# A change to a kernel

A Trainium2 kernel in Tile for eight cores. Each change is traced through the code before it is run; then its result is given, and at the end why.

## The inputs

From the reference program:

~~~python
kernel_name = 'mk_macaron_d1_jaxref_r4_72aa84'
~~~

The reference program's inputs, by name, type and shape, before any split over the cores:

~~~text
L0_attn_x: bfloat16 [8, 512, 512]
L0_attn_W_q: bfloat16 [512, 512]
L0_attn_W_k: bfloat16 [512, 128]
L0_attn_W_v: bfloat16 [512, 128]
L0_attn_W_o: bfloat16 [512, 512]
L0_ffn_w_gate: bfloat16 [512, 2048]
L0_ffn_w_up: bfloat16 [512, 2048]
L0_ffn_w_down: bfloat16 [2048, 512]
~~~

## The kernel

This version passes the check below.

~~~python
import numpy as np
import concourse.bass as bass
from concourse import mybir
BF = mybir.dt.bfloat16
F16 = mybir.dt.float16
F32 = mybir.dt.float32
I16 = mybir.dt.int16
U16 = mybir.dt.uint16
Alu = mybir.AluOpType
Act = mybir.ActivationFunctionType
AX = mybir.AxisListType.X
D, S, I = 512, 512, 2048
EPS = 1e-5
def input_shard_spec():
    return {"L0_attn_x": (("core_a", "core_b", "hbm"), None, None)}
def _tables():
    half = 16
    freqs = 1.0 / 10000.0 ** (np.arange(half, dtype=np.float32) / half)
    ang = np.arange(S, dtype=np.float32)[:, None] * freqs[None, :]
    cos, sin = np.cos(ang).astype(np.float32), np.sin(ang).astype(np.float32)
    c = np.zeros((32, S), np.float32)
    s = np.zeros((32, S), np.float32)
    c[0::2], c[1::2] = cos.T, cos.T
    s[0::2], s[1::2] = -sin.T, sin.T
    swap = np.zeros((128, 128), np.float32)
    for i in range(128):
        swap[i, i ^ 1] = 1.0
    r = np.float32(32.0 ** -0.25)
    return np.tile(c, (4, 1)) * r, np.tile(s, (4, 1)) * r, swap, np.eye(128, dtype=np.float32)
def kernel(tc, ins, outs):
    nc = tc.nc
    x_in = ins["L0_attn_x"]
    out = outs[0]
    V, A, G, PE = nc.vector, nc.scalar, nc.gpsimd, nc.tensor
    const = tc.sbuf_pool(name="const", bufs=1)
    work = tc.sbuf_pool(name="work", bufs=2)
    psum = tc.psum_pool(name="psum", bufs=1)
    with const as cp, work as wp, psum as pp, tc.manual_schedule():
        xb = [cp.tile([128, D], BF, name=f"xb{t}") for t in range(4)]
        xr = x_in[0].rearrange("(t p) d -> t p d", p=128)
        ctab, stab, swapm, eye = _tables()
        ident = cp.tile([128, 128], F16, name="ident")
        swp = cp.tile([128, 128], F16, name="swp")
        cos_t = cp.tile([128, S], F16, name="cos_t")
        sin_t = cp.tile([128, S], F16, name="sin_t")
        wg = [cp.tile([128, 4, 512], BF, name=f"wg{b}") for b in range(4)]
        wu = [cp.tile([128, 4, 512], BF, name=f"wu{b}") for b in range(4)]
        wd = [cp.tile([128, 4, 512], BF, name=f"wd{b}") for b in range(4)]
        wq = cp.tile([128, 4, 512], BF, name="wq")
        wk = cp.tile([128, 4, 128], BF, name="wk")
        wv = cp.tile([128, 4, 128], BF, name="wv")
        wo = cp.tile([128, 4, 512], BF, name="wo")
        gr = ins["L0_ffn_w_gate"].rearrange("(k p) i -> p k i", p=128)
        ur = ins["L0_ffn_w_up"].rearrange("(k p) i -> p k i", p=128)
        dr = ins["L0_ffn_w_down"].rearrange("(b p j) h -> b p j h", p=128, j=4)
        def ld_g(e, b):
            e.dma_start(out=wg[b][:], in_=gr[:, :, b * 512:(b + 1) * 512])
        def ld_u(e, b):
            e.dma_start(out=wu[b][:], in_=ur[:, :, b * 512:(b + 1) * 512])
        def ld_d(e, b):
            e.dma_start(out=wd[b][:], in_=dr[b])
        def ld_w(e, dst, name):
            e.dma_start(out=dst[:], in_=ins[name].rearrange("(k p) i -> p k i", p=128))
        sy, sc = nc.sync, nc.scalar
        sy.dma_start(out=xb[0][:], in_=xr[0])
        sc.dma_start(out=xb[1][:], in_=xr[1])
        G.dma_start(out=ident[:], in_=nc.inline_tensor(eye, name="eye_c")[:, :])
        ld_g(sy, 0)
        ld_u(sc, 0)
        sy.dma_start(out=xb[2][:], in_=xr[2])
        sy.dma_start(out=xb[3][:], in_=xr[3])
        ld_g(sy, 1)
        ld_u(sy, 1)
        ld_d(sy, 0)
        ld_g(sy, 2)
        ld_u(sy, 2)
        ld_d(sy, 1)
        ld_g(sy, 3)
        ld_u(sy, 3)
        ld_d(sy, 2)
        ld_d(sy, 3)
        ld_w(sy, wk, "L0_attn_W_k")
        ld_w(sy, wq, "L0_attn_W_q")
        ld_w(sy, wv, "L0_attn_W_v")
        ld_w(sy, wo, "L0_attn_W_o")
        G.dma_start(out=swp[:], in_=nc.inline_tensor(swapm, name="swap_c")[:, :])
        G.dma_start(out=cos_t[:], in_=nc.inline_tensor(ctab, name="cos_c")[:, :])
        G.dma_start(out=sin_t[:], in_=nc.inline_tensor(stab, name="sin_c")[:, :])
        nhalf = cp.tile([128, 1], F32, name="nhalf")
        G.memset(nhalf[:], -0.5)
        warm = cp.tile([128, 1], F32, name="warm")
        A.activation(warm[:], nhalf[:], Act.Silu)
        vv = cp.tile([128, 4, 4, 33], F16, name="vv")
        G.memset(vv[:], 1.0)
        turn = [0]
        def bank(tag="sa"):
            return pp.tile([128, 512], F32, name=tag, tag=tag, bufs=4 if tag == "sa" else 2)
        def bank2():
            turn[0] = (turn[0] + 1) % 3
            tag = "sb" if turn[0] == 0 else "sa"
            return [bank(tag), bank(tag)]
        def acc_tile(i, shape):
            return pp.tile(shape, F32, name=f"acc{i}", tag=f"acc{i}", bufs=1)
        def ln_stats(src):
            st = wp.tile([128, 6], F32, name="bnst", tag="bnst", bufs=3)
            V.bn_stats(st[:], src)
            return src, st
        def ln_rstd(sv):
            src, st = sv
            mv = wp.tile([128, 2], F32, name="bnmv", tag="bnmv", bufs=3)
            rs = wp.tile([128, 2], F32, name="bnrs", tag="bnrs", bufs=3)
            V.bn_aggr(mv[:], st[:])
            V.tensor_scalar(rs[:, 0:1], mv[:, 1:2], EPS, None, Alu.add)
            G.tensor_tensor(rs[:, 1:2], rs[:, 0:1], nhalf[:], Alu.pow)
            return src, mv, rs
        def ln_norm(sv):
            src, mv, rs = sv
            xn = wp.tile([128, D], F16, name="xn", tag="xn", bufs=3)
            V.tensor_scalar(xn[:], src, mv[:, 0:1], rs[:, 1:2], Alu.subtract, Alu.mult)
            return xn
        def ln_a(*srcs):
            sv = [ln_stats(x) for x in srcs]
            sv = [ln_rstd(x) for x in sv]
            return [ln_norm(x) for x in sv]
        def t_tile():
            return pp.tile([128, 4, 128], F16, name="tp", tag="sa", bufs=4)
        def ln_b(xn, dstT, t):
            tp = t_tile()
            for k in range(4):
                PE.transpose(tp[:, k, :], xn[:, k * 128:(k + 1) * 128], ident[:])
            A.copy(dstT[:, :, t * 128:(t + 1) * 128], tp[:])
        class Ffn:
            def __init__(self, xT, c0, n, tanh=False):
                self.xT, self.c0, self.n, self.tanh = xT, c0, n, tanh
                self.s, self.hs = {}, {}
            def mm(self, ps, w, b, j0, js):
                n = self.n
                lw = w[b][:].rearrange("p k (c j) -> p k j c", j=4)
                for j in js:
                    for k in range(4):
                        PE.matmul(ps[:, j * n:(j + 1) * n], lhsT=lw[:, k, j0 + j, :],
                                  rhs=self.xT[:, k, self.c0:self.c0 + n], start=(k == 0), stop=(k == 3))
            def gu(self, b):
                n, J = self.n, 512 // self.n
                s16 = wp.tile([128, 4, n], F16, name="s16", tag="s16", bufs=3)
                u16 = wp.tile([128, 4, n], F16, name="u16", tag="u16", bufs=2)
                for j0 in range(0, 4, J):
                    gp, up = bank2()
                    self.mm(gp, wg, b, j0, range(J))
                    A.activation(s16[:, j0:j0 + J, :], gp[:].rearrange("p (j n) -> p j n", j=J), Act.Silu)
                    self.mm(up, wu, b, j0, range(J))
                    A.copy(u16[:, j0:j0 + J, :], up[:].rearrange("p (j n) -> p j n", j=J))
                self.s[b] = s16, u16
            def gu_steps(self, b):
                n = self.n
                s16 = wp.tile([128, 4, n], F16, name="s16", tag="s16", bufs=3)
                u16 = wp.tile([128, 4, n], F16, name="u16", tag="u16", bufs=2)
                t16 = wp.tile([128, 4, n], F16, name="t16", tag="t16", bufs=1)
                g16 = wp.tile([128, 4, n], F16, name="g16", tag="g16", bufs=1)
                self.s[b] = s16, u16
                gp = bank("sb")
                gv = gp[:].rearrange("p (j n) -> p j n", j=4)
                self.mm(gp, wg, b, 0, (0, 1))
                yield
                self.mm(gp, wg, b, 0, (2, 3))
                A.activation(t16[:], gv, Act.Tanh, scale=0.5)
                A.copy(g16[:], gv)
                G.tensor_tensor(t16[:], t16[:], g16[:], Alu.mult)
                G.tensor_tensor(t16[:], t16[:], g16[:], Alu.add)
                yield
                up = bank("sb")
                self.mm(up, wu, b, 0, (0, 1))
                yield
                self.mm(up, wu, b, 0, (2, 3))
                A.copy(u16[:], up[:].rearrange("p (j n) -> p j n", j=4))
                G.tensor_tensor(s16[:], t16[:], u16[:], Alu.mult)
                yield
            def sp(self, b, hmul=None):
                for _ in self.sp_steps(b, hmul):
                    pass
            def sp_steps(self, b, hmul=None):
                n = self.n
                s16, u16 = self.s.pop(b)
                if self.tanh:
                    h = s16
                else:
                    h = wp.tile([128, 4, n], F16, name="h", tag="h", bufs=2)
                    V.tensor_tensor(h[:], s16[:], u16[:], Alu.mult)
                ab = wp.tile([128, 7, n], F16, name="ab", tag="ab", bufs=2)
                V.tensor_single_scalar(ab[:, 0:4, :].bitcast(U16), h[:].bitcast(U16), 0x7FFF, Alu.bitwise_and)
                V.tensor_scalar(ab[:, 4:7, :].bitcast(I16), ab[:, 0:3, :].bitcast(I16), 1, None, Alu.add)
                yield
                mx = wp.tile([128, 2, 2, n], F16, name="mx", tag="mx", bufs=1)
                V.tensor_tensor(mx[:, 0], ab[:, 2:5:2, :], ab[:, 3:6:2, :], Alu.max)
                V.tensor_tensor(mx[:, 1], ab[:, 2:5:2, :], ab[:, 3:6:2, :], Alu.min)
                yield
                th = wp.tile([128, 2, 2, n], F16, name="th", tag="th", bufs=1)
                a0 = ab[:, 1:5, :]
                pr = bass.AP(a0.tensor, a0.offset, [list(a0.ap[0]), [2 * n, 2], [3 * n, 2], [1, n]])
                def bc(i):
                    return mx[:, i].unsqueeze(2).to_broadcast([128, 2, 2, n])
                V.tensor_tensor(th[:], pr, bc(0), Alu.min)
                yield
                V.tensor_tensor(th[:], th[:], bc(1), Alu.max)
                mk = wp.tile([128, 4, n], F16, name="mk", tag="mk", bufs=2)
                V.tensor_tensor(mk[:], ab[:, 0:4, :], th[:].rearrange("p a b n -> p (a b) n"), Alu.is_ge)
                hs = wp.tile([128, 4, n], F16, name="hs", tag="hs", bufs=4)
                (hmul or G).tensor_tensor(hs[:], mk[:], h[:], Alu.mult)
                self.hs[b] = hs
                yield
            def dn(self, b, accs):
                hs = self.hs.pop(b)
                for tt, acc in enumerate(accs):
                    for j in range(4):
                        PE.matmul(acc[:], lhsT=hs[:, j, tt * 128:(tt + 1) * 128], rhs=wd[b][:, j, :],
                                  start=(b == 0 and j == 0), stop=(b == 3 and j == 3))
        x1 = [cp.tile([128, D], F32, name=f"x1_{t}") for t in range(4)]
        x2 = [cp.tile([128, D], F32, name=f"x2_{t}") for t in range(4)]
        xT1 = cp.tile([128, 4, S], F16, name="xT1")
        xT2 = cp.tile([128, 4, S], F16, name="xT2")
        xT3 = xT1
        qT = [cp.tile([128, S], F16, name=f"qT{m}") for m in range(4)]
        kT = cp.tile([128, S], F16, name="kT")
        def rope_proj(dst, lw, c0):
            n = 256
            ps = bank()
            for k in range(4):
                PE.matmul(ps[:, 0:n], lhsT=lw(k), rhs=xT2[:, k, c0:c0 + n], start=(k == 0), stop=(k == 3))
            q16 = wp.tile([128, n], F16, name="q16", tag="q16", bufs=3)
            A.copy(q16[:], ps[:, 0:n])
            return q16, dst, c0
        def rope_fin(st):
            q16, dst, c0 = st
            n = 256
            ps = bank("sb")
            PE.matmul(ps[:, 0:n], lhsT=swp[:], rhs=q16[:], start=True, stop=True)
            t1 = wp.tile([128, n], F16, name="t1", tag="t1", bufs=2)
            t2 = wp.tile([128, n], F16, name="t2", tag="t2", bufs=2)
            G.tensor_tensor(t1[:], q16[:], cos_t[:, c0:c0 + n], Alu.mult)
            V.tensor_tensor(t2[:], ps[:, 0:n], sin_t[:, c0:c0 + n], Alu.mult)
            V.tensor_tensor(dst[:, c0:c0 + n], t1[:], t2[:], Alu.add)
        def qkv(half):
            c0 = half * 256
            prev = rope_proj(kT, lambda k: wk[:, k, :], c0)
            for m in range(4):
                cur = rope_proj(qT[m], lambda k: wq[:, k, m * 128:(m + 1) * 128], c0)
                rope_fin(prev)
                prev = cur
            for i in range(2):
                t = 2 * half + i
                ps = bank()
                for k in range(4):
                    PE.matmul(ps[:, 0:128], lhsT=xT2[:, k, t * 128:(t + 1) * 128], rhs=wv[:, k, :], start=(k == 0), stop=(k == 3))
                A.copy(vv[:, t, :, 0:32], ps[:, 0:128].rearrange("p (g d) -> p g d", g=4))
            rope_fin(prev)
        def two():
            return [acc_tile(i, [128, 512]) for i in range(2)]
        def emit1(t0, acc):
            for i in range(2):
                V.scalar_tensor_tensor(x1[t0 + i][:], acc[i][:], 0.5, xb[t0 + i][:], Alu.mult, Alu.add)
            return ln_a(x1[t0][:], x1[t0 + 1][:])
        fa, fb = Ffn(xT1, 0, 256), Ffn(xT1, 256, 256)
        xn = ln_a(xb[0][:], xb[1][:])
        for t in range(2):
            ln_b(xn[t], xT1, t)
        fa.gu(0)
        xn = ln_a(xb[2][:], xb[3][:])
        fa.sp(0)
        for t in range(2):
            ln_b(xn[t], xT1, 2 + t)
        fa.gu(1)
        fa.sp(1)
        fa.gu(2)
        acc = two()
        fa.dn(0, acc)
        fa.sp(2)
        fa.gu(3)
        fa.dn(1, acc)
        fa.sp(3)
        fb.gu(0)
        fa.dn(2, acc)
        fb.sp(0)
        fb.gu(1)
        fa.dn(3, acc)
        xn = emit1(0, acc)
        fb.sp(1)
        fb.gu(2)
        acc = two()
        fb.dn(0, acc)
        fb.sp(2)
        fb.gu(3)
        A.activation(warm[:], nhalf[:], Act.Exp)
        for t in range(2):
            ln_b(xn[t], xT2, t)
        fb.sp(3, V)
        qkv(0)
        fb.dn(1, acc)
        fb.dn(2, acc)
        fb.dn(3, acc)
        xn = emit1(2, acc)
        for t in range(2):
            ln_b(xn[t], xT2, 2 + t)
        qkv(1)
        pend, av, o16 = {}, {}, {}
        cur = {}
        def score(t, m, g):
            if g == 0:
                cur["p"] = wp.tile([128, 4, 512], F16, name="p16", tag="p16", bufs=3)
                cur["n"] = wp.tile([128, 4], F32, name="nm", tag="nm", bufs=4)
            p16, nm = cur["p"], cur["n"]
            ps = bank()
            PE.matmul(ps[:], lhsT=qT[m][32 * g:32 * g + 32, t * 128:(t + 1) * 128],
                      rhs=kT[32 * g:32 * g + 32, :], start=True, stop=True)
            V.tensor_reduce(nm[:, g:g + 1], ps[:], AX, Alu.max, negate=True)
            A.activation(p16[:, g, :], ps[:], Act.Exp, bias=nm[:, g:g + 1])
            if g == 3:
                pT = wp.tile([128, 16, 128], F16, name="pT", tag="pT", bufs=4)
                nc.sync.dma_start_transpose(pT[:], p16[:].rearrange("p g k -> p (g k)"))
                pend[t, m] = pT
        def av_steps(t, m):
            if m == 0:
                o16[t] = wp.tile([128, 16, 32], F16, name="o16", tag="o16", bufs=2)
            if m % 2 == 0:
                av[0] = acc_tile(1, [128, 8, 33])
            a = av[0]
            pT = pend.pop((t, m))
            for g in range(4):
                for kt in range(4):
                    PE.matmul(a[:, 4 * (m % 2) + g, :], lhsT=pT[:, 4 * g + kt, :], rhs=vv[:, kt, g, :],
                              start=(kt == 0), stop=(kt == 3))
                if g < 3:
                    yield
            if m % 2 == 1:
                rc = wp.tile([128, 8], F32, name="rc", tag="rc", bufs=2)
                V.reciprocal(rc[:], a[:, :, 32])
                V.tensor_tensor(o16[t][:, 4 * m - 4:4 * m + 4, :], a[:, :, 0:32],
                                rc[:].unsqueeze(2).to_broadcast([128, 8, 32]), Alu.mult)
            yield
        def fin_steps(t):
            yield
            tp = t_tile()
            of = o16.pop(t)[:].rearrange("p h d -> p (h d)")
            for k in range(4):
                PE.transpose(tp[:, k, :], of[:, k * 128:(k + 1) * 128], ident[:])
            oT = wp.tile([128, 4, 128], F16, name="oT", tag="oT", bufs=2)
            A.copy(oT[:], tp[:])
            yield
            yield
            ps = bank()
            for k in range(4):
                PE.matmul(ps[:], lhsT=oT[:, k, :], rhs=wo[:, k, :], start=(k == 0), stop=(k == 3))
            yield
            V.tensor_tensor(x2[t][:], ps[:], x1[t][:], Alu.add)
            sv = ln_stats(x2[t][:])
            yield
            sv = ln_rstd(sv)
            yield
            xn = ln_norm(sv)
            yield
            ln_b(xn, xT3, t)
            yield
        yb = xb
        every = [cp.tile([128, 8, D], BF, name=f"every{t}") for t in range(4)]
        f2 = [Ffn(xT3, t * 128, 128, tanh=(t < 2)) for t in range(4)]
        acc2 = {}
        def emit2(t):
            V.scalar_tensor_tensor(yb[t][:], acc2[t][:], 0.25 if f2[t].tanh else 0.5, x2[t][:], Alu.mult, Alu.add)
        def fdn(t, b):
            if b == 0:
                acc2[t] = acc_tile(1 if t == 3 else 0, [128, 512])
            f2[t].dn(b, [acc2[t]])
            if b == 3:
                emit2(t)
        LAG = 3
        u = 0
        ready = -1
        def un(fn, i, *a):
            if 0 <= i < 16:
                return fn(f2[i // 4], i % 4, *a)
        def un_gu(i):
            un(lambda f, b: f.gu(b), i)
        def un_sp(i, eng=None):
            un(lambda f, b: f.sp(b, eng), i)
        def un_dn(i):
            if 0 <= i < 16:
                fdn(i // 4, i % 4)
        live = []
        def dn_steps(i):
            t, b = divmod(i, 4)
            if b == 0:
                acc2[t] = acc_tile(0, [128, 512])
            hs = f2[t].hs.pop(b)
            for j in range(4):
                PE.matmul(acc2[t][:], lhsT=hs[:, j, :], rhs=wd[b][:, j, :],
                          start=(b == 0 and j == 0), stop=(b == 3 and j == 3))
                if j < 3:
                    yield
            yield
            if b == 3:
                emit2(t)
            yield
        for s in range(17):
            if 9 <= s:
                live.append(f2[(s - 9) // 4].gu_steps((s - 9) % 4))
            if 11 <= s:
                live.append(f2[(s - 11) // 4].sp_steps((s - 11) % 4))
            if s >= LAG:
                live.append(av_steps((s - LAG) // 4, (s - LAG) % 4))
            if s >= 13:
                live.append(dn_steps(s - 13))
            if s >= 7 and s % 4 == 3:
                live.append(fin_steps((s - 7) // 4))
            for sub in range(4):
                if s < 16:
                    score(s // 4, s % 4, sub)
                for g in list(live):
                    if next(g, 0) == 0:
                        live.remove(g)
        u = 8
        A.activation(warm[:], nhalf[:], Act.Silu)
        assert u == 8
        orr = out.rearrange("r (t p) d -> t p r d", p=128)
        with tc.collective(replica_groups=[list(range(8))], shared_outs=[e[:] for e in every], sems=4) as cc:
            incs = {}
            def send(t):
                incs[t] = cc.remote_dma_broadcast_einops(every[t][:], yb[t][:], remote_sem=cc.sems[t], repeat="R p f -> S p R f")
            def recv(t):
                cc.wait_inc(cc.sems[t], incs[t], acquire=[every[t][:]])
                nc.sync.dma_start(out=orr[t], in_=every[t][:])
            un_sp(6)
            live.append(av_steps(3, 2))
            def drain():
                while live:
                    for g in list(live):
                        if next(g, 0) == 0:
                            live.remove(g)
            drain()
            un_gu(8)
            un_sp(7)
            un_dn(4)
            un_dn(5)
            live.append(av_steps(3, 3))
            drain()
            live.append(fin_steps(3))
            u = 9
            while u < 18:
                for _ in range(3):
                    for g in list(live):
                        if next(g, 0) == 0:
                            live.remove(g)
                if u == 12:
                    drain()
                un_gu(u)
                if u == 9:
                    un_dn(6)
                un_dn(u - 2)
                un_sp(u - 1 if u == 9 else -1, V)
                un_sp(u, V)
                if u == 11:
                    send(0)
                    send(1)
                if u == 14:
                    recv(0)
                    recv(1)
                    send(2)
                u += 1
            send(3)
            recv(2)
            recv(3)
~~~

## The check

Each version is built for the chip and then run in the instruction-level simulator with its race detector on. The run must end, and the outputs must be finite and agree with the reference within bounds. A version can fail by a data race, a semaphore race, a deadlock, NaN or inf, wrong values, a read of memory that it has not written, or a refusal by the build. The simulator fills memory that was never written with NaN and refuses most reads of bytes that still belong to an earlier tile. Tile gives a tile its slot at its first write; tiles of one tag take their slots in the order in which the code first writes them, while other ready work may be reordered; a deadlock over slots is found when the kernel is built.

## Change 1, to the kernel above

~~~diff
--- before.py
+++ after.py
@@ -155,25 +155,29 @@
                 n = self.n
                 s16 = wp.tile([128, 4, n], F16, name="s16", tag="s16", bufs=3)
                 u16 = wp.tile([128, 4, n], F16, name="u16", tag="u16", bufs=2)
-                t16 = wp.tile([128, 4, n], F16, name="t16", tag="t16", bufs=1)
-                g16 = wp.tile([128, 4, n], F16, name="g16", tag="g16", bufs=1)
                 self.s[b] = s16, u16
                 gp = bank("sb")
                 gv = gp[:].rearrange("p (j n) -> p j n", j=4)
                 self.mm(gp, wg, b, 0, (0, 1))
                 yield
                 self.mm(gp, wg, b, 0, (2, 3))
-                A.activation(t16[:], gv, Act.Tanh, scale=0.5)
-                A.copy(g16[:], gv)
-                G.tensor_tensor(t16[:], t16[:], g16[:], Alu.mult)
-                G.tensor_tensor(t16[:], t16[:], g16[:], Alu.add)
+                if self.tanh:
+                    t16 = wp.tile([128, 4, n], F16, name="t16", tag="t16", bufs=1)
+                    g16 = wp.tile([128, 4, n], F16, name="g16", tag="g16", bufs=1)
+                    A.activation(t16[:], gv, Act.Tanh, scale=0.5)
+                    A.copy(g16[:], gv)
+                    G.tensor_tensor(t16[:], t16[:], g16[:], Alu.mult)
+                    G.tensor_tensor(t16[:], t16[:], g16[:], Alu.add)
+                else:
+                    A.activation(s16[:], gv, Act.Silu)
                 yield
                 up = bank("sb")
                 self.mm(up, wu, b, 0, (0, 1))
                 yield
                 self.mm(up, wu, b, 0, (2, 3))
                 A.copy(u16[:], up[:].rearrange("p (j n) -> p j n", j=4))
-                G.tensor_tensor(s16[:], t16[:], u16[:], Alu.mult)
+                if self.tanh:
+                    G.tensor_tensor(s16[:], t16[:], u16[:], Alu.mult)
                 yield
             def sp(self, b, hmul=None):
                 for _ in self.sp_steps(b, hmul):
@@ -220,7 +224,9 @@
         xT2 = cp.tile([128, 4, S], F16, name="xT2")
         xT3 = xT1
         qT = [cp.tile([128, S], F16, name=f"qT{m}") for m in range(4)]
-        kT = cp.tile([128, S], F16, name="kT")
+        kz = [cp.tile([128, S], F16, name=f"kz{g}") for g in range(4)]
+        for g in range(4):
+            G.memset(kz[g][:], 0.0)
         def rope_proj(dst, lw, c0):
             n = 256
             ps = bank()
@@ -238,10 +244,15 @@
             t2 = wp.tile([128, n], F16, name="t2", tag="t2", bufs=2)
             G.tensor_tensor(t1[:], q16[:], cos_t[:, c0:c0 + n], Alu.mult)
             V.tensor_tensor(t2[:], ps[:, 0:n], sin_t[:, c0:c0 + n], Alu.mult)
-            V.tensor_tensor(dst[:, c0:c0 + n], t1[:], t2[:], Alu.add)
+            if dst is None:
+                for g in range(4):
+                    r = slice(32 * g, 32 * g + 32)
+                    V.tensor_tensor(kz[g][r, c0:c0 + n], t1[r, :], t2[r, :], Alu.add)
+            else:
+                V.tensor_tensor(dst[:, c0:c0 + n], t1[:], t2[:], Alu.add)
         def qkv(half):
             c0 = half * 256
-            prev = rope_proj(kT, lambda k: wk[:, k, :], c0)
+            prev = rope_proj(None, lambda k: wk[:, k, :], c0)
             for m in range(4):
                 cur = rope_proj(qT[m], lambda k: wq[:, k, m * 128:(m + 1) * 128], c0)
                 rope_fin(prev)
@@ -290,11 +301,11 @@
         fb.sp(2)
         fb.gu(3)
         A.activation(warm[:], nhalf[:], Act.Exp)
+        fb.dn(1, acc)
         for t in range(2):
             ln_b(xn[t], xT2, t)
         fb.sp(3, V)
         qkv(0)
-        fb.dn(1, acc)
         fb.dn(2, acc)
         fb.dn(3, acc)
         xn = emit1(2, acc)
@@ -309,8 +320,7 @@
                 cur["n"] = wp.tile([128, 4], F32, name="nm", tag="nm", bufs=4)
             p16, nm = cur["p"], cur["n"]
             ps = bank()
-            PE.matmul(ps[:], lhsT=qT[m][32 * g:32 * g + 32, t * 128:(t + 1) * 128],
-                      rhs=kT[32 * g:32 * g + 32, :], start=True, stop=True)
+            PE.matmul(ps[:], lhsT=qT[m][:, t * 128:(t + 1) * 128], rhs=kz[g][:], start=True, stop=True)
             V.tensor_reduce(nm[:, g:g + 1], ps[:], AX, Alu.max, negate=True)
             A.activation(p16[:, g, :], ps[:], Act.Exp, bias=nm[:, g:g + 1])
             if g == 3:
@@ -372,18 +382,6 @@
             if b == 3:
                 emit2(t)
         LAG = 3
-        u = 0
-        ready = -1
-        def un(fn, i, *a):
-            if 0 <= i < 16:
-                return fn(f2[i // 4], i % 4, *a)
-        def un_gu(i):
-            un(lambda f, b: f.gu(b), i)
-        def un_sp(i, eng=None):
-            un(lambda f, b: f.sp(b, eng), i)
-        def un_dn(i):
-            if 0 <= i < 16:
-                fdn(i // 4, i % 4)
         live = []
         def dn_steps(i):
             t, b = divmod(i, 4)
@@ -399,16 +397,19 @@
             if b == 3:
                 emit2(t)
             yield
-        for s in range(17):
-            if 9 <= s:
-                live.append(f2[(s - 9) // 4].gu_steps((s - 9) % 4))
-            if 11 <= s:
-                live.append(f2[(s - 11) // 4].sp_steps((s - 11) % 4))
-            if s >= LAG:
+        def run_step(s):
+            u = s - 9
+            if 0 <= u < 16:
+                live.append(f2[u // 4].gu_steps(u % 4))
+            for i, lag in ((u - 2, True), (u - 1, False)):
+                if 0 <= i < 16 and f2[i // 4].tanh == lag:
+                    live.append(f2[i // 4].sp_steps(i % 4, None if lag else V))
+            if LAG <= s < 16 + LAG:
                 live.append(av_steps((s - LAG) // 4, (s - LAG) % 4))
-            if s >= 13:
-                live.append(dn_steps(s - 13))
-            if s >= 7 and s % 4 == 3:
+            for i, lag in ((u - 4, True), (u - 2, False)):
+                if 0 <= i < 16 and f2[i // 4].tanh == lag:
+                    live.append(dn_steps(i))
+            if s >= 7 and s % 4 == 3 and s < 20:
                 live.append(fin_steps((s - 7) // 4))
             for sub in range(4):
                 if s < 16:
@@ -416,9 +417,9 @@
                 for g in list(live):
                     if next(g, 0) == 0:
                         live.remove(g)
-        u = 8
+        for s in range(17):
+            run_step(s)
         A.activation(warm[:], nhalf[:], Act.Silu)
-        assert u == 8
         orr = out.rearrange("r (t p) d -> t p r d", p=128)
         with tc.collective(replica_groups=[list(range(8))], shared_outs=[e[:] for e in every], sems=4) as cc:
             incs = {}
@@ -427,43 +428,18 @@
             def recv(t):
                 cc.wait_inc(cc.sems[t], incs[t], acquire=[every[t][:]])
                 nc.sync.dma_start(out=orr[t], in_=every[t][:])
-            un_sp(6)
-            live.append(av_steps(3, 2))
-            def drain():
-                while live:
-                    for g in list(live):
-                        if next(g, 0) == 0:
-                            live.remove(g)
-            drain()
-            un_gu(8)
-            un_sp(7)
-            un_dn(4)
-            un_dn(5)
-            live.append(av_steps(3, 3))
-            drain()
-            live.append(fin_steps(3))
-            u = 9
-            while u < 18:
-                for _ in range(3):
-                    for g in list(live):
-                        if next(g, 0) == 0:
-                            live.remove(g)
-                if u == 12:
-                    drain()
-                un_gu(u)
-                if u == 9:
-                    un_dn(6)
-                un_dn(u - 2)
-                un_sp(u - 1 if u == 9 else -1, V)
-                un_sp(u, V)
-                if u == 11:
+            s = 17
+            while s < 24 or live:
+                run_step(s)
+                if s == 18:
                     send(0)
+                if s == 21:
                     send(1)
-                if u == 14:
                     recv(0)
+                if s == 23:
+                    send(2)
                     recv(1)
-                    send(2)
-                u += 1
+                s += 1
             send(3)
             recv(2)
             recv(3)
~~~

### Trace

1. The hunks in order.
- `gu_steps`: tiles with `tanh` false now apply Silu straight from `gv` into `s16`. `t16`/`g16` exist only on the tanh path.
- `kT` becomes four zeroed tiles `kz[g]`, each [128, 512] F16.
- `rope_fin` with `dst is None` writes four 32-row slices; `qkv` passes None.
- `fb.dn(1, acc)` moves ahead of `ln_b` and `qkv(0)`.
- `score` contracts over 128 rows instead of 32.
- The `un_*` helpers go. `run_step(s)` serves every step, with two lags chosen by `tanh`.
- The tail inside the collective becomes `run_step` from s=17, and sends and receives move. Tags touched include mx, th, ab, mk, hs, h, s16, u16, sa, sb, acc0, acc1.

2. Is `kz` fully written before `score` reads it? `G.memset(kz[g][:], 0.0)` covers all 128 rows. `V.tensor_tensor(kz[g][r, c0:c0 + n], t1[r, :], t2[r, :], Alu.add)` then fills rows 32g..32g+31 for c0=0 and c0=256. Both inputs and the output start in quadrant g, so the Trainium skill's warning about two SBUF inputs in different quadrants does not apply. Tile tracks the memset-to-write order on the same tile.

3. Value of the score: rows outside r in `kz[g]` are 0.0, so the 128-row product adds finite qT values times zero. The result is the 32-row dot product of before. The shape is lhsT [128,128], rhs [128,512], output 512 fp32, which is one bank.

4. Space grows by 3072 bytes per partition, and the kernel is large. In bytes, with 32-byte padding:
- const: xb 4096, ident+swp 512, cos+sin 2048, wg/wu/wd 49152, wq+wk+wv+wo 10240, nhalf+warm 64, vv 1056, x1+x2 16384, xT1+xT2 8192, qT 4096, kz 4096, every 32768. Sum 132704.
- work: bn tiles 288, xn 3072, s16 6144, u16 4096, t16+g16 2048, h 4096, ab 7168, mx 2048, th 2048, mk 4096, hs 8192, q16 1536, t1+t2 2048, p16 12288, nm 128, pT 16384, o16 2048, rc 64, oT 2048. Sum 79840.
- Total 212544. The Trainium skill gives about 208 KiB usable on trn2, 224 less 16 for descriptors, which is 212992. It fits by a few hundred bytes, with little room for any hidden constant.
- PSUM: sa 4 + sb 2 + acc0 + acc1 = 8 banks, unchanged.

5. Moved `fb.dn(1, acc)`: hs[1] comes from `fb.sp(1)`, earlier. acc was started by `fb.dn(0, acc)`; b=1 has neither start nor stop. The group order 0,1,2,3 is kept.

6. Generator timing: each step gives four `next` calls. `gu_steps` finishes `s16` and `u16` in its fourth; `sp_steps` sets `hs` in its fourth; `dn_steps` does j=0..3 in four, and `emit2` in the fifth, which is sub 0 of the following step.
- i=0: gu s=9, sp s=11, dn s=13.
- i=7: gu s=16, sp s=18, dn s=20.
- i=8: gu s=17, sp s=18, dn s=19.
- i=15: gu s=24, sp s=25, dn s=26, emit s=27. `live` is non-empty after s=24 because a finished generator lingers one sub, so the loop continues to the end.
Every pop follows its set.

7. `fin_steps(3)` starts at s=19 (`s < 20`), after `av_steps(3,3)` normalised at s=18 sub 3. Its eighth `next` runs `ln_b` at s=20 sub 3, and gu(12) begins at s=21. xT3 is written before it is read.

8. Sends: emit2(0) is at s=17 and `send(0)` after s=18. emit2(1) is at s=21 sub 0 and `send(1)` after it. emit2(2) is at s=23 sub 0 and `send(2)` after it. `send(3)` follows the loop. Each `recv(t)` follows its `send(t)` on every core and uses its own `cc.sems[t]`, so no increments mix.

9. Does the lag change overfill a tag? At s=18 both sp7 and sp8 are live. In sub 1, sp7 writes `mx` and then sp8 writes its `mx`, with bufs=1. sp7's readers of `mx` are in subs 2 and 3, later in the code. The same holds for `th`. Likewise dn8 first writes a new acc0 at s=19, while tile 1's group runs through dn7 at s=20 and emits at s=21. In strict code order, V (for mx) and PE (for acc0) would each wait on work behind them.

10. Testing that against the stated slot rule: only first writes within a tag keep code order, and other ready work may move. mx7 precedes mx8 and th7 precedes th8. The rest of sp7 needs th7, mk7 and hs7, each ahead of tile 8's in its tag, so it can finish and free `mx`. hs7 needs a slot freed by dn3. For acc0, dn6 and dn7 need only hs6 and hs7; emit2(1) needs only x2[1]. None waits on dn8. hs10 needs hs6 freed by dn6, and hs12 needs hs8 freed by dn8, so no cycle closes. What remains open is whether `tc.manual_schedule()` restricts reordering; its body is not printed.

11. Other tags. s16 at s=18: 7 and 8 are live and 9 takes the third slot, 6 having been freed at s=17. u16 has two slots and each is read one step after writing. pT and acc1 see no change. `ab`, `mk` and `h` have two each, enough for sp7 and sp8.

12. Arithmetic: the tanh path gives (tanh+1)·g·u, twice silu(g)·u, and `emit2` uses 0.25. The Silu path multiplies `s16*u16` in `sp_steps` and uses 0.5. gu(8) at s=17 is the first Silu tile, and `self.tanh` agrees with `emit2` for every t.

13. Weighing: values, reads and semaphores close. Two risks remain. One is the overlap on `mx`, `th` and acc0, which would be a deadlock if code order were rigid, but which has no cycle under the stated rule that other ready work may be reordered. The other is the margin of a few hundred bytes. The riskiest new access is dn8's first write of acc0; it is closed by `emit2(1)` depending on nothing of tile 2. The forecast is a pass, with deadlock as the main alternative.

Verdict before the run: it passes the check (chance of passing: 60 in 100).

### Result

The version deadlocked.

~~~text
concourse.bass_interp.DeadlockException: Deadlock detected!
Tile mx_2225 (needed by I-2226, InstTensorTensor from kernel.py::198) is waiting for a slot of tag 'mx' (without tag= or offset=, a tile's tag is its name) of pool 'work' (bufs=1); all of that tag's slots are held by mx_2222.
If the tiles on a line above must be live at the same time, raise bufs= for their tag or give some of them another tag.
Core 0, ins I-2227, InstTensorTensor from kernel.py::199 deadlocked waiting for instruction I-2226, InstTensorTensor from kernel.py::198 to start in instruction I-2227
Core 0, ins I-2243, InstTensorTensor from kernel.py::206 deadlocked waiting for instruction I-2227, InstTensorTensor from kernel.py::199 to start in instruction I-2243
Core 0, ins I-2245, InstTensorTensor from kernel.py::206 deadlocked waiting for instruction I-2226, InstTensorTensor from kernel.py::198 to complete in instruction I-2245
Core 0, ins I-2245, InstTensorTensor from kernel.py::206 deadlocked waiting for instruction I-2243, InstTensorTensor from kernel.py::206 to start in instruction I-2245
Core 0, ins I-2260, InstTensorTensor from kernel.py::208 deadlocked waiting for instruction I-2243, InstTensorTensor from kernel.py::206 to complete in instruction I-2260
Core 0, ins I-2260, InstTensorTensor from kernel.py::208 deadlocked waiting for instruction I-2245, InstTensorTensor from kernel.py::206 to start in instruction I-2260
Core 0, ins I-2262, InstTensorTensor from kernel.py::210 deadlocked waiting for instruction I-2260, InstTensorTensor from kernel.py::208 to complete in instruction I-2262
Core 0, ins I-2264, InstTensorTensor from kernel.py::212 deadlocked waiting for instruction I-2262, InstTensorTensor from kernel.py::210 to complete in instruction I-2264
Core 0, ins I-2265, InstTensorTensor from concourse/kern
~~~

## Trying a fix

Step 9 found it: I-2226 is sp8's first `mx` write, `mx_2225`; `mx_2222` is sp7's tile. The message shows sp7's reader I-2243 waiting for I-2227 to start, so V keeps code order. Step 9's `acc0` overlap on PE needs mending too.

~~~diff
--- before.py
+++ after.py
@@ -387,5 +387,5 @@
             t, b = divmod(i, 4)
             if b == 0:
-                acc2[t] = acc_tile(0, [128, 512])
+                acc2[t] = acc_tile(1 if t == 2 else 0, [128, 512])
             hs = f2[t].hs.pop(b)
             for j in range(4):
@@ -404,5 +404,8 @@
             for i, lag in ((u - 2, True), (u - 1, False)):
                 if 0 <= i < 16 and f2[i // 4].tanh == lag:
-                    live.append(f2[i // 4].sp_steps(i % 4, None if lag else V))
+                    if i == 7:
+                        f2[1].sp(3)
+                    else:
+                        live.append(f2[i // 4].sp_steps(i % 4, None if lag else V))
             if LAG <= s < 16 + LAG:
                 live.append(av_steps((s - LAG) // 4, (s - LAG) % 4))
~~~

At s=18 `f2[1].sp(3)` emits every reader of sp7's `mx` and `th` before sp8 starts. Tile 2 accumulates in `acc1`, whose last attention reader stands at s=18, before dn8 at s=19; tile 3 takes `acc0` at s=23, after emit2(1) at s=21. No space is added. Any fault behind the deadlock remains the risk, so a pass is likely but not certain. Chance of passing: 86 in 100.

The patched version passed the check.

The run confirms that both edits together build and pass; the patched version was not run on a chip. The patch cures the fault. It gives up the step-by-step interleaving of sp7 with the other generators at s=18, and keeps both lags. Neither edit ran alone, so the `acc_tile(1 if t == 2 else 0` line is not proven necessary by a run, though the order on PE calls for it.

## Why change 1 failed

The deciding rule is that the Vector queue here runs in code order, so a first write that waits for a slot also holds every Vector instruction behind it. The likely source is the printed `tc.manual_schedule()`.

Before the change, each `sp_steps` ran alone: either `sp` ran it straight through, or one was appended per step and reached its fourth yield in sub 3. For acc0, `un_dn(7)` and its `emit2(1)` stood at u=9, before dn8 at u=10.

On a chip. The build stops while the instructions are being ordered, so no program exists and nothing reaches a chip.

The trace in hindsight. Step 10 dismissed what step 9 had found. It leaned on "other ready work may move" to let sp7's reader pass sp8's blocked write on the same Vector queue, and left `tc.manual_schedule()` open. That `with` item is printed, and "may" promises nothing.

Step 9's second case was dropped the same way in step 10, and step 13 repeats the error when it calls dn8's first write closed by `emit2(1)`. dn8's first acc0 write at s=19 precedes dn7's matmuls at s=20 and `emit2(1)` at s=21. In code order that would also block; no run showed it, since the build stopped at `mx`. The patched version has no such conflict, since tile 2 takes acc1.

Step 11 is loose too: tanh tiles read `u16` inside `gu_steps`, not a step later. Its "pT and acc1 see no change" is false of acc1: tile 3 took acc1 through `fdn` in the first kernel and takes acc0 through `dn_steps` after the change. Step 6 has `gu_steps` finish `s16` in its fourth `next`; Silu tiles finish it in the second. The byte sums in step 4 recount correctly.

To carry over. When a change overlaps more tiles of one tag than it has slots in a kernel under `tc.manual_schedule()`, write out each engine's instructions in emitted order. Check that no use that must free the slot stands behind the waiting first write in that engine's queue, or depends on an instruction that does. Do not count on reordering to rescue it.
